# A change to a kernel

A Trainium2 kernel in Tile for eight cores. Each change is traced through the code before it is run; then its result is given, and at the end why.

## The inputs

From the reference program:

~~~python
kernel_name = 'mk_macaron_d2_jaxref_r8_62f761'
~~~

The reference program's inputs, by name, type and shape, before any split over the cores:

~~~text
L0_attn_x: bfloat16 [4, 512, 128]
L0_attn_qkv_w: bfloat16 [3072, 128]
L0_attn_out_w: bfloat16 [128, 1024]
L0_attn_bias_p: bfloat16 [16, 1, 1]
L0_attn_bias_a: bfloat16 [16, 1, 1]
L0_attn_rope_freqs: bfloat16 [32]
L0_ffn_gate_w: bfloat16 [32, 128]
L0_ffn_gate_b: bfloat16 [32]
L0_ffn_w1: bfloat16 [32, 129, 512]
L0_ffn_w2: bfloat16 [32, 513, 128]
L1_attn_Wq: bfloat16 [128, 128]
L1_attn_Wk: bfloat16 [128, 128]
L1_attn_Wv: bfloat16 [128, 128]
L1_attn_Wo: bfloat16 [128, 128]
L1_ffn_w_gate: bfloat16 [352, 128]
L1_ffn_w_up: bfloat16 [352, 128]
L1_ffn_w_down: bfloat16 [128, 352]
~~~

## The kernel

This version passes the check below. Parts that the changes do not touch are left out, as marked.

~~~python
import numpy as np
import concourse.bass as bass
from concourse.replica_groups import get_hbm_peer
from concourse import mybir
BF = mybir.dt.bfloat16
F32 = mybir.dt.float32
FR = mybir.dt.float32r
F16 = mybir.dt.float16
I32 = mybir.dt.int32
A = mybir.AluOpType
AF = mybir.ActivationFunctionType
AX = mybir.AxisListType
G = [list(range(8))]
EPS = 1e-5
MAGIC = 1.5 * 2.0**22
RTIE = 1.0 + 2.0**-21
def input_shard_spec():
    e8 = ("core_a", "core_b", "hbm")
    return {
        "L0_attn_x": (("core_a", "core_b"), None, None),
        "L0_attn_out_w": (None, "hbm"),
        "L0_attn_bias_p": ("hbm", None, None),
# ... lines 23 to 63 left out
def kernel(tc, ins, outs):
    nc = tc.nc
    out = outs[0]
    V, S, T, P = nc.vector, nc.scalar, nc.tensor, nc.gpsimd
# ... lines 68 to 75 left out
    with contextlib.ExitStack() as es:
# ... lines 77 to 81 left out
        def ct(shape, dt, name):
            return cp.tile(shape, dt, name=name)
        mmc = [0]
        def mm_tile(name="mm", dt=F32, slot=None):
            if slot is None:
                slot = mmc[0] % 2
                mmc[0] += 1
            return ps_mm.tile([128, 512 if dt == F32 else 1024], dt, name=name, tag="mm%d" % slot)
        def acc_pair(name):
            return [ps_acc.tile([128, 512], F32, name=name + str(i), tag="acc%d" % i) for i in range(2)]
        def act_tables(set_id, ap):
            S.add_instruction(
                mybir.InstLoadActFuncSet(
                    act_func_set_id=set_id, name=nc.get_next_instruction_name(),
                    ins=[S.lower_ap(ap)], outs=[S.lower_ap(ap)],
                )
            )
        ET = mybir.EngineType
        es.enter_context(tc.manual_schedule(engines={ET.PE, ET.Activation, ET.DVE, ET.Pool}))
        fillers = []
        def F(n=1):
            for _ in range(n):
                if fillers:
                    fillers.pop(0)()
        pos = ct([128, 512], F32, "pos")
        P.iota(pos[:], [[1, 512]], base=0, channel_multiplier=0, allow_small_or_imprecise_dtypes=True)
        dist = wp.tile([128, 896], F32, name="dist", tag="ee", bufs=3)
        P.iota(dist[:], [[1, 896]], base=-384, channel_multiplier=-1, allow_small_or_imprecise_dtypes=True)
        xb = ct([128, 4, 128], BF, "xb")
        nc.sync.dma_start(out=xb[:], in_=ins["L0_attn_x"][0].rearrange("(t p) d -> p t d", p=128))
        cst = ct([128, 516], F32, "cst")
        S.dma_start(out=cst[:], in_=cst_d.ap())
        ident = cst[:, 0:128]
        gwb = ct([32, 128], BF, "gwb")
        nc.sync.dma_start(out=gwb[:], in_=ins["L0_ffn_gate_w"][:, :])
        pa = ct([128, 2, 8], BF, "pa")
        for j, nm_ in enumerate(("L0_attn_bias_p", "L0_attn_bias_a")):
            src = ins[nm_][:, 0, 0]
            nc.sync.dma_start(out=pa[:, j, :], in_=bass.AP(tensor=src.tensor, offset=src.offset, ap=[[0, 128], [1, 8]]))
        frb = ct([128, 1], BF, "frb")
        for i in range(4):
            nc.sync.dma_start(out=frb[32 * i : 32 * i + 32, :], in_=ins["L0_attn_rope_freqs"][:].unsqueeze(1))
        w1 = ins["L0_ffn_w1"]
        w2 = ins["L0_ffn_w2"]
        w1sb = ct([128, 4, 512], BF, "w1sb")
        nc.sync.dma_start(out=w1sb[:], in_=w1[:, 0:128, :].rearrange("e d j -> d e j"))
        b1sb = ct([1, 4, 512], BF, "b1sb")
        nc.sync.dma_start(out=b1sb[:], in_=w1[:, 128:129, :].rearrange("e o j -> o e j"))
        w2sb = ct([128, 4, 4, 128], BF, "w2sb")
        for e in range(4):
            nc.sync.dma_start(out=w2sb[:, e], in_=w2[e, 0:512, :].rearrange("(c j) o -> j c o", j=128))
        b2sb = ct([1, 4, 128], BF, "b2sb")
        nc.sync.dma_start(out=b2sb[:], in_=w2[:, 512:513, :].rearrange("e o j -> o e j"))
        wqkv = ct([128, 3, 4, 128], BF, "wqkv")
        for j in range(3):
            P.dma_start(
                out=wqkv[:, j],
                in_=ins["L0_attn_qkv_w"][bass.ds(half * 512 + j * 1024, 512), :].rearrange("(t p) d -> p t d", p=128),
            )
        owb = ct([128, 4, 128], BF, "owb")
        nc.sync.dma_start(out=owb[:], in_=ins["L0_attn_out_w"][:, :].rearrange("d (t f) -> d t f", f=128))
        augw = ct([2, 2, 2, 128], F16, "augw")
        P.dma_start(
            out=augw[:].rearrange("p j g c -> p (j g c)"), in_=aug_d.ap()[bass.ds(half, 1)].rearrange("a p c -> (a p) c")
        )
        augp = ct([2, 512], F16, "augp")
        nc.sync.dma_start(out=augp[:], in_=augp_d.ap())
        wq1 = ct([128, 2, 64], BF, "wq1")
        nc.sync.dma_start(out=wq1[:, 0, :], in_=ins["L1_attn_Wq"][:, :])
        nc.sync.dma_start(out=wq1[:, 1, :], in_=ins["L1_attn_Wk"][:, :])
        wv1 = ct([128, 64], BF, "wv1")
        nc.sync.dma_start(out=wv1[:], in_=ins["L1_attn_Wv"][:, :])
        wo1b = ct([128, 2, 128], BF, "wo1b")
        P.memset(wo1b[:], 0.0)
        wos = ins["L1_attn_Wo"][:, :]
        for i in range(4):
            for l in range(2):
                nc.sync.dma_start(
                    out=wo1b[16 * i + 8 * l : 16 * i + 8 * l + 8, :, :],
                    in_=wos.rearrange("(g i r) d -> i r g d", i=4, r=8)[i],
                )
        wfb = ct([96, 256], BF, "wfb")
        V.memset(wfb[:], 0.0)
        nc.sync.dma_start(out=wfb[0:44, 0:128], in_=ins["L1_ffn_w_gate"][:, :])
        nc.sync.dma_start(out=wfb[0:44, 128:256], in_=ins["L1_ffn_w_up"][:, :])
        nc.sync.dma_start(out=wfb[64:96, 0:176], in_=ins["L1_ffn_w_down"][:, :].rearrange("o (h j) -> (o h) j", h=2))
        identb = ct([128, 128], BF, "identb")
        P.tensor_copy(identb[:], ident)
        epsc = ct([128, 1], F32, "epsc")
        V.memset(epsc[:], EPS)
        onesz = ct([1, 16], BF, "onesz")
        P.memset(onesz[:], 0.0)
        P.memset(onesz[:, 0:8], 1.0)
        ones8 = ct([1, 8], BF, "ones8")
        P.memset(ones8[:], 1.0)
        hg6 = ct([1, 1], F32, "hg6")
        V.memset(hg6[:], 0.0)
        act_tables(6, hg6[:])
        S.activation(dist[:], dist[:], AF.Abs)
        onesf = ct([128, 128], F32, "onesf")
        V.memset(onesf[:], 1.0)
        pac = ct([128, 3, 8], F32, "pac")
        frq = ct([128, 1], F32, "frq")
        cosT = ct([128, 512], F32, "cosT")
        sinT = ct([128, 512], F32, "sinT")
        Lt = wp.tile([128, 8, 896], F32, name="Lt", tag="lt")
        Et = wp.tile([128, 8, 512], F32, name="Et", tag="every")
        VH = ct([128, 4, 8, 128], FR, "VH")
        wT = ct([128, 3, 512], BF, "wT")
        wR = ct([128, 2, 512], BF, "wR")
        owT = ct([128, 4, 128], F32, "owT")
        ang = wp.tile([128, 512], F32, name="ang", tag="ta", bufs=2)
        nn = wp.tile([128, 512], F32, name="nn", tag="tb", bufs=2)
        RB = 1.5 * 2.0**23
        C1 = 6.28125
        C2 = float(2 * np.pi - C1)
        PI = 3.1415925
        ropes = [
            lambda: V.tensor_copy(frq[:], frb[:]),
            lambda: V.tensor_scalar(ang[:], pos[:], frq[:, 0:1], None, A.mult),
            lambda: V.tensor_scalar(nn[:], ang[:], float(1 / (2 * np.pi)), RB, A.mult, A.add),
            lambda: V.tensor_scalar(nn[:], nn[:], RB, None, A.subtract),
            lambda: V.scalar_tensor_tensor(ang[:], nn[:], -C1, ang[:], A.mult, A.add),
            lambda: V.scalar_tensor_tensor(ang[:], nn[:], -C2, ang[:], A.mult, A.add),
            lambda: V.tensor_scalar(nn[:], ang[:], float(np.pi / 2), float(-2 * np.pi), A.is_gt, A.mult),
            lambda: V.scalar_tensor_tensor(nn[:], ang[:], float(np.pi / 2), nn[:], A.add, A.add),
            lambda: V.tensor_scalar(ang[:], ang[:], PI, -PI, A.min, A.max),
            lambda: V.tensor_scalar(nn[:], nn[:], PI, -PI, A.min, A.max),
        ]
        def R(n):
            for _ in range(n):
                if ropes:
                    ropes.pop(0)()
        def sines():
            act_tables(9, hg6[:])
            S.activation(cosT[:], nn[:], AF.Sin)
            S.activation(sinT[:], ang[:], AF.Sin)
            P.tensor_scalar(sinT[:], sinT[:], cst[:, 256:257], None, A.mult)
        def bias_tables(h0, h1):
            for h in range(h0, h1):
                S.activation(Lt[:, h, :], dist[:], AF.Ln, scale=pac[:, 1, h : h + 1], bias=1.0)
        def bias_factors(h0, h1):
            for h in range(h0, h1):
                S.activation(Et[:, h, :], Lt[:, h, 256:768], AF.Exp, scale=pac[:, 2, h : h + 1])
        def w_transposes(j):
            ps = ps_sc.tile([128, 2048], BF, name="wtp", tag="sc")
            for t in range(4):
                T.transpose(ps[:, t * 128 : t * 128 + 128], wqkv[:, j, t, :] if j < 3 else owb[:, t, :], identb[:])
            if j == 3:
                V.tensor_copy(owT[:].rearrange("p t d -> p (t d)"), ps[:, 0:512])
                return
            V.tensor_copy(wT[:, j, :], ps[:, 0:512])
            if j < 2:
                src = wT[:, j, :].rearrange("p (h two f) -> p h two f", two=2, f=32)
                dst = wR[:, j, :].rearrange("p (h two f) -> p h two f", two=2, f=32)
                P.tensor_copy(dst[:, :, 0, :], src[:, :, 1, :])
                P.tensor_copy(dst[:, :, 1, :], src[:, :, 0, :])
        gs = ct([128, 2], F32, "gs")
        g2 = ct([128, 2], F32, "g2")
        uns = ct([128, 1], F32, "uns")
        unsi = ct([128, 1], I32, "unsi")
        safe8 = ct([128, 1], F32, "safe8")
        def gram(j):
            gp = ps_sc.tile([128, 2, 512], F32, name="gram", tag="sc")[:, 0, :]
            for t in range(4):
                w_ = wT[:, j, t * 128 : t * 128 + 128]
                T.matmul(gp[:, t * 128 : t * 128 + 128], w_, w_, start=True, stop=True)
            gj = wp.tile([128, 512], F32, name="gj", tag="pt", bufs=4)
            S.activation(gj[:], gp, AF.Square, accum_out=gs[:, j : j + 1])
        def gram_flag():
            gp = ps_sc.tile([128, 2, 512], F32, name="gram", tag="sc")[:, 0, :]
            T.matmul(gp[:, 0:2], onesf[:], gs[:], start=True, stop=True)
            V.tensor_copy(g2[:], gp[:, 0:2])
            V.tensor_scalar(uns[:], g2[:, 0:1], g2[:, 1:2], float(30.0**4 / 2.0**16), A.mult, A.is_ge)
            V.tensor_copy(unsi[:], uns[:])
            V.tensor_scalar(safe8[:], uns[:], -0.125, 0.125, A.mult, A.add)
        def bias_params():
            V.tensor_scalar(pac[:, 0:2, :], pa[:], 0.01, None, A.max)
            V.tensor_scalar(pac[:, 2, :], pac[:, 0, :], -1.0, None, A.mult)
            V.tensor_scalar(pac[:, 0, :], pac[:, 0, :], -8.0, None, A.mult)
        x32 = ct([128, 4, 128], F32, "x32")
        V.tensor_copy(x32[:], xb[:])
        def layernorm(x, nt, xn, during=None):
            st = wp.tile([128, nt, 6], F32, name="lnst", tag="lnst")
            mv = wp.tile([128, nt, 2], F32, name="lnmv", tag="lnmv")
            for t in range(nt):
                V.bn_stats(st[:, t, :], x[:, t, :])
            for t in range(nt):
                V.bn_aggr(mv[:, t, :], st[:, t, :])
            rs = wp.tile([128, nt], F32, name="lnrs", tag="lnrs")
            S.activation(rs[:], mv[:, :, 1], AF.Ln, bias=epsc[:, 0:1])
            S.activation(rs[:], rs[:], AF.Exp, scale=-0.5)
            if during:
                during()
            for t in range(nt):
                V.tensor_scalar(xn[:, t, :], x[:, t, :], mv[:, t, 0:1], rs[:, t : t + 1], A.subtract, A.mult)
        def transpose_split(xn, nt, xh, xl):
            ps = mm_tile("xT")
            for t in range(nt):
                T.transpose(ps[:, t * 128 : t * 128 + 128], xn[:, t, :], ident)
            S.copy(xh, ps[:, 0 : nt * 128])
            V.tensor_tensor(xl, ps[:, 0 : nt * 128], xh, A.subtract)
        def transpose_hi(xn, nt, xh):
            ps = mm_tile("xT", slot=1)
            for t in range(nt):
                T.transpose(ps[:, t * 128 : t * 128 + 128], xn[:, t, :], ident)
            S.copy(xh, ps[:, 0 : nt * 128])
            return ps
        def warm_up(n, wu=None):
            if wu is None:
                wu = acc_pair("warm")[0][:]
            for i in range(n):
                T.matmul(wu, wT[:, 0, 0:128], wT[:, i % 3, :], start=True, stop=True)
        def quant(x, nb, np_, dst, floor, tag, xn=None, c=None, gate=None):
            am = wp.tile([np_, nb], F32, name="qam", tag=tag + "am")
            V.tensor_reduce(am[:], x, AX.X, A.max, apply_absolute_value=True)
            yield
            sc = wp.tile([np_, nb], F32, name="qsc", tag=tag + "sc")
            V.tensor_scalar(sc[:], am[:], 1.0 / 6.0, floor, A.mult, A.max)
            yield
            rs = wp.tile([np_, nb], F32, name="qrs", tag=tag + "rs")
            V.tensor_scalar(rs[:], sc[:], RTIE, None, A.mult)
            yield
            V.reciprocal(rs[:], rs[:])
            if gate:
                gate(rs)
            yield
            V.tensor_tensor(xn, x, rs[:].unsqueeze(2).to_broadcast([np_, nb, 16]), A.mult)
            yield
            V.tensor_scalar(c.bitcast(I32), xn.bitcast(I32), 0x7F800000, None, A.bitwise_and)
            yield
            V.tensor_scalar(c, c, 1.0, MAGIC, A.max, A.mult)
            yield
            V.tensor_tensor(xn, xn, c, A.add)
            yield
            V.tensor_tensor(xn, xn, c, A.subtract)
            yield
            V.tensor_tensor(dst, xn, sc[:].unsqueeze(2).to_broadcast([np_, nb, 16]), A.mult)
            yield
        bg = [iter(())]
        def B(n):
            for _ in range(n):
                next(bg[0], None)
        gwT = ct([128, 64], BF, "gwT")
        def prep_gate():
            ps = mm_tile("gwps", BF)
            T.transpose(ps[:, 0:32], gwb[:], identb[0:32, 0:32])
            V.tensor_copy(gwT[:].rearrange("p (l e) -> p l e", l=2), ps[:, 0:32].unsqueeze(1).to_broadcast([128, 2, 32]))
        def moe(xn, xh, xl, idx):
            lg = mm_tile("lg")
            T.matmul(lg[0:64, :], gwT[:], xh, start=True, stop=False)
            T.matmul(lg[0:64, :], gwT[:], xl, start=False, stop=True)
            F()
            v8 = wp.tile([64, 8], F32, name="v8", tag="v8")
            V.max(v8[:], lg[0:64, :])
            nm = wp.tile([64, 1], F32, name="nm", tag="nm")
            V.tensor_scalar(nm[:], v8[:, 0:1], -1.0, None, A.mult)
            ex = wp.tile([64, 512], F32, name="ex", tag="av0", bufs=2)[:]
            sm = wp.tile([64, 1], F32, name="sm", tag="sm")
            S.activation(ex, lg[0:64, :], AF.Exp, bias=nm[:, 0:1], accum_out=sm[:])
            mk = wp.tile([64, 512], F32, name="mk", tag="mk")
            V.tensor_scalar(mk[:], lg[0:64, :], v8[:, 7:8], None, A.is_ge)
            F()
            rs = wp.tile([64, 1], F32, name="mrs", tag="mrs")
            V.reciprocal(rs[:], sm[:])
            M = wp.tile([64, 512], F32, name="M", tag="M")
            V.scalar_tensor_tensor(M[:], ex, rs[:, 0:1], mk[:], A.mult, A.mult)
            R(1)
            mt = mm_tile("mt")
            for t in range(4):
                T.transpose(mt[:, t * 32 : t * 32 + 32], M[0:32, t * 128 : t * 128 + 128], ident[0:32, 0:32])
            MT = wp.tile([128, 4, 32], F32, name="MT", tag="MT")
            V.tensor_copy(MT[:].rearrange("p t e -> p (t e)"), mt[:, 0:128])
            F()
            mg = mm_tile("mg")
            for t in range(4):
                T.matmul(mg[:, 0:32], xn[:, t, :], MT[:, t, :], start=(t == 0), stop=(t == 3))
            ms = wp.tile([128, 8, 4], F32, name="ms", tag="ms")
            V.tensor_copy(ms[:].rearrange("p a b -> p (a b)"), mg[:, 0:32])
            mr = wp.tile([128, 8, 4], F32, name="mr", tag="mr")
            with tc.collective(replica_groups=G, shared_outs=[mr[:]], sems=1, alternate_barrier_sems=True) as cc:
                inc = cc.remote_dma_broadcast_einops(mr[:], ms[:], remote_sem=cc.sems[0], rearrange="R P S F -> S P R F")
                F(2)
                hp = mm_tile("hp")
                for ec in range(16):
                    T.matmul(
                        hp[:, ec * 16 : ec * 16 + 16], b1sb[:, ec // 4, (ec % 4) * 128 : (ec % 4) * 128 + 128], onesz[:],
                        start=(ec == 0), stop=False, skip_group_check=True,
                    )
                cc.wait_inc(cc.sems[0], inc, acquire=[mr[:]])
            mhl = wp.tile([128, 4, 2, 8], F16, name="mhl", tag="mhl")
            mre = mr[:].rearrange("p r e -> p e r")
            V.tensor_copy(mhl[:, :, 0, :], mre)
            V.tensor_tensor(mhl[:, :, 1, :], mre, mhl[:, :, 0, :], A.subtract)
            for ec in range(16):
                e, c = ec // 4, ec % 4
                T.matmul(
                    hp[:, ec * 16 : ec * 16 + 16], w1sb[:, e, c * 128 : c * 128 + 128],
                    mhl[:, e].rearrange("p a b -> p (a b)"), start=False, stop=(ec == 15), skip_group_check=True,
                )
            B(4)
            hs = wp.tile([128, 16, 8], F32, name="hs", tag="hs")
            V.tensor_reduce(hs[:], hp[:, 0:256].rearrange("p (a l r) -> p a r l", l=2, r=8), AX.X, A.add)
            hg = wp.tile([128, 16, 8], F32, name="hg", tag="hg")
            S.activation(hg[:], hs[:], AF.Gelu)
            F()
            act_tables(6, hg6[0:1, 0:1])
            B(2)
            hh = wp.tile([128, 16, 2, 8], F16, name="hh", tag="hh")
            V.tensor_copy(hh[:, :, 0, :], hg[:])
            V.tensor_tensor(hh[:, :, 1, :], hg[:], hh[:, :, 0, :], A.subtract)
            F()
            op = mm_tile("op")
            T.matmul(op[0:16, :], onesz[:], b2sb[:].rearrange("o e d -> o (e d)"), start=True, stop=False, skip_group_check=True)
            for e in range(4):
                for c in range(4):
                    T.matmul(
                        op[0:16, e * 128 : e * 128 + 128], hh[:, e * 4 + c].rearrange("p l r -> p (l r)"), w2sb[:, e, c, :],
                        start=False, stop=(e == 3 and c == 3), skip_group_check=True,
                    )
            osb = wp.tile([16, 512], F32, name="osb", tag="mk")
            V.tensor_copy(osb[:], op[0:16, :])
            oall = wp.tile([64, 128], F32, name="oall", tag="oall")
            with tc.collective(replica_groups=G, shared_outs=[oall[:]], sems=1, alternate_barrier_sems=True) as cc:
                inc = 0
                for l in range(2):
                    inc += cc.remote_dma_broadcast_einops(
                        oall[32 * l : 32 * l + 32, :], osb[8 * l : 8 * l + 8, :], remote_sem=cc.sems[0],
                        rearrange="R S (e d) -> S (R e) d", sizes={"e": 4},
                    )
                B(3)
                F(2)
                cc.wait_inc(cc.sems[0], inc, acquire=[oall[:]])
            return M, oall
        wall = ct([128, 8, 152], F32, "wall")
        wsrc = ct([128, 152], F32, "wsrc")
        def blocks(ap):
            return ap.rearrange("p (b s) -> p b s", s=16)
        def prep_weights():
            wa = wp.tile([128, 2, 512], F32, name="wa", tag="pt", bufs=4)
            wf, wz, wc = wa[0:96, 0, 0:256], wa[0:96, 0, 256:512], wa[0:96, 1, 0:256]
            wn = wa[0:96, 1, 256:512]
            V.tensor_copy(wf, wfb[:])
            V.memset(wsrc[:], 0.0)
            yield
            yield from quant(blocks(wf), 16, 96, blocks(wz), 1e-12, "w", blocks(wn), blocks(wc))
            ps = ps_sc.tile([128, 2, 512], F32, name="wgp", tag="sc")[:, 0, :]
            T.transpose(ps[:, 0:44], wz[0:44, 0:128], ident[0:44, 0:44])
            T.transpose(ps[:, 44:88], wz[0:44, 128:256], ident[0:44, 0:44])
            T.transpose(ps[0:88, 88:120], wz[64:96, 0:88], ident[64:96, 64:96])
            T.transpose(ps[0:88, 120:152], wz[64:96, 88:176], ident[64:96, 64:96])
            yield
            S.copy(wsrc[:, 0:88], ps[:, 0:88])
            S.copy(
                wsrc[0:88, 88:152].rearrange("p (s h o) -> p s h o", s=2, h=2),
                ps[0:88, 88:152].rearrange("p (s o h) -> p s h o", s=2, h=2),
            )
            yield
        bg[0] = prep_weights()
        xn = ct([128, 4, 128], F32, "xn")
        xh = ct([128, 512], F16, "xh")
        xl = ct([128, 512], F16, "xl")
        layernorm(x32, 4, xn)
        bias_params()
        R(1)
        prep_gate()
        transpose_split(xn, 4, xh[:], xl[:])
        bias_tables(0, 2)
        wqp = ct([128, 2, 2, 128], BF, "wqp")
        wo1 = ct([128, 2, 128], F32, "wo1")
        maskb = ct([128, 128], BF, "maskb")
        grp8 = ct([128, 128], FR, "grp8")
        negid = ct([128, 128], FR, "negid")
        def attn1_weights():
            P.tensor_copy(maskb[:], cst[:, 128:256])
            P.tensor_scalar(negid[:], ident, -1.0, None, A.mult)
            P.tensor_copy(grp8[:], cst[:, 260:388])
            P.memset(wqp[:], 0.0)
            for j in range(2):
                for g in range(2):
                    for l in range(3):
                        P.tensor_copy(
                            wqp[:, j, g, :].rearrange("p (i f) -> p i f", f=32)[:, :, 8 * l : 8 * l + 8],
                            wq1[:, j, g * 32 : g * 32 + 32].rearrange("p (i f) -> p i f", f=8),
                        )
            P.tensor_copy(wo1[:], wo1b[:])
        def value_ones():
            for t in range(4):
                P.tensor_copy(VH[:, t, :, 64:128], onesf[:, 0:64].unsqueeze(1).to_broadcast([128, 8, 64]))
        fillers += [
            lambda: (R(1)),
            lambda: (bias_tables(2, 4)),
            lambda: (bias_tables(4, 6), R(3)),
            lambda: (bias_tables(6, 8), act_tables(10, hg6[:]), R(5)),
            lambda: (value_ones()),
            lambda: (sines()),
            lambda: (w_transposes(0), w_transposes(1)),
            lambda: (gram(0), gram(1), w_transposes(2)),
            lambda: (bias_factors(0, 2), gram_flag(), w_transposes(3)),
        ]
        M, oall = moe(xn, xh[:], xl[:], 0)
        attn1_weights()
        yp = mm_tile("yp")
        for t in range(4):
            T.matmul(yp[:, t * 128 : t * 128 + 128], M[:, t * 128 : t * 128 + 128], oall[:], start=True, stop=True)
        xf = x32[:].rearrange("p t d -> p (t d)")
        V.scalar_tensor_tensor(xf, yp[:], 0.5, xf, A.mult, A.add)
        layernorm(x32, 4, xn, lambda: B(2))
        warm_up(10)
        xps = transpose_hi(xn, 4, xh[:])
        bias_factors(2, 4)
        VL = wp.tile([128, 4, 8, 64], FR, name="VL", tag="vl8")
        def project_v(t, vp):
            T.matmul(vp, xh[:, t * 128 : t * 128 + 128], wT[:, 2, :], start=True, stop=False)
            T.matmul(vp, xl[:, t * 128 : t * 128 + 128], wT[:, 2, :], start=False, stop=True)
        def values_high(t, vp):
            S.copy(VH[:, t, :, 0:64], vp.rearrange("p (h f) -> p h f", f=64))
        def values_rest(t, vp):
            T.matmul(vp, negid[:], VH[:, t, :, 0:64], start=False, stop=True, skip_group_check=True)
        def values_low(t, vp):
            S.copy(VL[:, t], vp.rearrange("p (h f) -> p h f", f=64))
        oT = wp.tile([128, 4, 512], F32, name="oT", tag="big8")
        halves = {}
        def project_mm(pr, j, a, slot=0):
            p_ = mm_tile("qa", slot=slot)
            T.matmul(p_[:], (wT, wR)[a][:, j, pr * 128 : pr * 128 + 128], xh[:], start=True, stop=True)
            return p_
        def project_rot(p_, j, a):
            t_ = wp.tile([128, 512], F32, name="ta", tag=("ta", "tb")[a], bufs=2)
            V.tensor_tensor(t_[:], p_[:], (cosT, sinT)[a][:], A.mult)
            if a == 0:
                halves[0] = t_
                return None
            qr = wp.tile([128, 512], FR, name="qr%d" % j, tag="qr%d" % j, bufs=2)
            P.tensor_tensor(qr[:], halves[0][:], t_[:], A.add)
            return qr
        def project(pr, j):
            project_rot(project_mm(pr, j, 0), j, 0)
            return project_rot(project_mm(pr, j, 1), j, 1)
        def attn0(true_max):
            yps = []
            rots = {}
            mrows = {}
            scs = {}
            def row_max(pr):
                q_, k_ = rots[pr]
                if True:
                    mrow = wp.tile([1, 2, 512], F32, name="mrow", tag="rc")
                    mcol = wp.tile([128, 2, 4], F32, name="mcol", tag="mcol")
                    for i in range(2):
                        for t in range(4):
                            sc = ps_sc.tile([128, 2, 512], F32, name="scm", tag="sc")
                            T.matmul(
                                sc[:, 0, :], q_[64 * i : 64 * i + 64, t * 128 : t * 128 + 128], k_[64 * i : 64 * i + 64, :],
                                start=True, stop=True, tile_position=(64 * i, 0),
                            )
                            zz = wp.tile([128, 2, 512], F32, name="zm", tag="ee", bufs=3)
                            V.scalar_tensor_tensor(
                                zz[:, 0, :], Lt[:, 2 * pr + i, 384 - 128 * t : 896 - 128 * t], pac[:, 0, 2 * pr + i : 2 * pr + i + 1],
                                sc[:, 0, :], A.mult, A.add,
                            )
                            V.tensor_reduce(mcol[:, i, t : t + 1], zz[:, 0, :], AX.X, A.max, negate=True)
                            mp = mm_tile("mp", slot=0)
                            T.transpose(mp[0:1, 0:128], mcol[:, i, t : t + 1], ident)
                            V.tensor_copy(mrow[:, i, t * 128 : t * 128 + 128], mp[0:1, 0:128])
                mrows[pr] = mrow
            def scores(pr, kt):
                if kt == 0 and true_max:
                    row_max(pr)
                q_, k_ = rots[pr]
                sc = ps_sc.tile([128, 2, 512], F32, name="sc", tag="sc")
                for i in range(2):
                    T.matmul(
                        sc[:, i, :], k_[64 * i : 64 * i + 64, kt * 128 : kt * 128 + 128], q_[64 * i : 64 * i + 64, :],
                        start=True, stop=not true_max, tile_position=(64 * i, 0), skip_group_check=true_max,
                    )
                    if true_max:
                        T.matmul(sc[:, i, :], onesf[0:1, :], mrows[pr][:, i, :], start=False, stop=True, skip_group_check=True)
                scs[pr, kt] = sc
            def probs(pr, kt, between=None):
                sc = scs[pr, kt]
                zz = wp.tile([128, 2, 512], F32, name="zz", tag="ee", bufs=3)
                pt = wp.tile([128, 2, 512], FR, name="pt", tag="pt", bufs=4)
                if kt == 1 and not true_max:
                    S.activation(zz[:], sc[:], AF.Exp, scale=safe8[:, 0:1])
                    P.tensor_tensor(pt[:], zz[:], Et[:, 2 * pr : 2 * pr + 2, :], A.mult)
                else:
                    for i in range(2):
                        h = 2 * pr + i
                        V.scalar_tensor_tensor(
                            zz[:, i, :], Lt[:, h, 384 - 128 * kt : 896 - 128 * kt], pac[:, 0, h : h + 1], sc[:, i, :], A.mult, A.add
                        )
                    if between:
                        between()
                    S.activation(pt[:], zz[:], AF.Exp, scale=0.125 if true_max else safe8[:, 0:1])
                return pt
            def values(pr, kt, pt, acc, first, last):
                for i in range(2):
                    h = 2 * pr + i
                    T.matmul(acc[i][:], VH[:, kt, h, :], pt[:, i, :], start=first, stop=False, skip_group_check=True)
                    T.matmul(acc[i][0:64, :], VL[:, kt, h, :], pt[:, i, :], start=False, stop=last, skip_group_check=True)
            rcs = {}
            def normalize(pr, acc):
                rc = [wp.tile([64, 2, 256], F32, name="rc", tag=("ta", "tb")[c], bufs=2) for c in range(2)]
                for c in range(2):
                    for i in range(2):
                        S.activation(rc[c][:, i, :], acc[i][64:128, 256 * c : 256 * c + 256], AF.Ln)
                    S.activation(rc[c][:], rc[c][:], AF.Exp, scale=-1.0)
                    for i in range(2):
                        V.tensor_tensor(
                            oT[64 * i : 64 * i + 64, pr, 256 * c : 256 * c + 256],
                            acc[i][0:64, 256 * c : 256 * c + 256], rc[c][:, i, :], A.mult,
                        )
            def evacuate(pr, acc):
                av = [wp.tile([128, 512], F32, name="av", tag="av%d" % i, bufs=2) for i in range(2)]
                S.copy(av[0][:], acc[0][:])
                V.tensor_copy(av[1][:], acc[1][:])
                rcs[pr] = av
            def normalize_ln(pr):
                rc = wp.tile([64, 2, 512], F32, name="rc", tag="rc")
                for i in range(2):
                    S.activation(rc[:, i, :], rcs[pr][i][64:128], AF.Ln)
                rcs[pr] = (rcs[pr], rc)
            def normalize_sb(pr):
                av, rc = rcs[pr]
                S.activation(rc[:], rc[:], AF.Exp, scale=-1.0)
            def normalize_mul(pr):
                av, rc = rcs[pr]
                for i in range(2):
                    (V if i < pr else P).tensor_tensor(
                        oT[64 * i : 64 * i + 64, pr, :], av[i][0:64, :], rc[:, i, :], A.mult
                    )
            def out_proj(pr):
                if not yps:
                    yps.append(mm_tile("yo", slot=1))
                yp = yps[0]
                for t in range(4):
                    T.matmul(
                        yp[:, t * 128 : t * 128 + 128], oT[:, pr, t * 128 : t * 128 + 128], owT[:, pr, :],
                        start=(pr == 0 and t == 0), stop=(pr == 3), skip_group_check=True,
                    )
            if true_max:
                rots[0] = [project(0, j) for j in range(2)]
            else:
                V.tensor_tensor(xl[:], xps[:, 0:512], xh[:], A.subtract)
                rots[0] = []
                first = []
                for j in range(2):
                    p_ = ps_sc.tile([128, 2, 512], F32, name="qa0", tag="sc")
                    for a in range(2):
                        T.matmul(p_[:, a, :], (wT, wR)[a][:, j, 0:128], xh[:], start=True, stop=True)
                    first.append(p_)
                vps = [mm_tile("vp", slot=i)[:] for i in range(2)]
                for f_ in (project_v, values_high, values_rest, values_low):
                    for i, t in enumerate((0, 2)):
                        f_(t, vps[i])
                for j in range(2):
                    t_ = [wp.tile([128, 512], F32, name="ta", tag=("ta", "tb")[a], bufs=2) for a in range(2)]
                    for a in range(2):
                        V.tensor_tensor(t_[a][:], first[j][:, a, :], (cosT, sinT)[a][:], A.mult)
                    qr = wp.tile([128, 512], FR, name="qr%d" % j, tag="qr%d" % j, bufs=2)
                    (P if j == 0 else V).tensor_tensor(qr[:], t_[0][:], t_[1][:], A.add)
                    rots[0].append(qr)
                B(99)
                with tc.collective(
                    replica_groups=G, shared_outs=[wall[:]], sems=1, alternate_barrier_sems=True
                ) as cc:
                    inc = cc.remote_dma_broadcast_einops(wall[:], wsrc[:], remote_sem=cc.sems[0], repeat="R p f -> S p R f")
                    cc.wait_inc(cc.sems[0], inc, acquire=[wall[:]])
            if true_max:
                units = [(pr, kt) for pr in range(4) for kt in range(4)]
                for pr in range(4):
                    acc = acc_pair("acc")
                    for kt in range(4):
                        scores(pr, kt)
                        values(pr, kt, probs(pr, kt), acc, kt == 0, kt == 3)
                    normalize(pr, acc)
                    out_proj(pr)
                    if pr < 3:
                        rots[pr + 1] = [project(pr + 1, j) for j in range(2)]
            else:
                units = [(pr, kt) for pr in range(4) for kt in (1, 0, 2, 3)]
                parts = [(pr, j, a) for pr in range(1, 4) for j in range(2) for a in range(2)]
                pmm = {}
                def part_mm(k):
                    if k < 12:
                        pmm[k] = project_mm(*parts[k], slot=k % 2 if k < 7 else 0)
                def part_rot(k):
                    if k < 12:
                        pr_, j_, a_ = parts[k]
                        q_ = project_rot(pmm[k], j_, a_)
                        if a_ == 1:
                            rots.setdefault(pr_, []).append(q_)
                part_mm(0)
                part_mm(1)
                scores(*units[0])
                scores(*units[1])
                vps = [t_[:] for t_ in acc_pair("vps")]
                pts = {}
                accs = {}
                def do_values(w):
                    pw = w // 4
                    if w % 4 == 0:
                        return
                    if w % 4 == 1:
                        accs[pw] = acc_pair("acc")
                    values(pw, units[w][1], pts[w], accs[pw], w % 4 == 1, w % 4 == 3)
                def first_values(pw):
                    values(pw, 1, pts[4 * pw], accs[pw], False, False)
                early = {0: (0, 1), 1: (2, 3), 2: (4, 5), 3: (6,)}
                for u in range(16):
                    m, pw = u % 4, u // 4
                    def next_first():
                        if u < 15:
                            pts[u + 1] = probs(*units[u + 1])
# ... lines 697 to 740 left out
                    elif u == 1:
                        warm_up(6)
                do_values(15)
                normalize_mul(2)
# ... lines 745 to 748 left out
        ysb = wp.tile([128, 512], F32, name="ysb", tag="ysb")
# ... lines 750 to 753 left out
        def pair_exchange(dst, src, during=None):
            with tc.collective(replica_groups=G, shared_outs=[dst], sems=1, alternate_barrier_sems=True) as cc:
                for arm in tc.SwitchCoreId([ET.Pool], n=128):
                    peer = get_hbm_peer(arm.pa)
                    cc.remote_dma(
                        dst, src, remote_sem=cc.sems[0], pid=peer.peer_pid, routing_id=peer.peer_routing_id,
                        dma_engine_mask=peer.peer_dma_mask,
                    )
                if during:
                    during()
                cc.wait_inc(cc.sems[0], 16, acquire=[dst])
        ypart = wp.tile([128, 512], F32, name="ypart", tag="every")
        pair_exchange(ypart[:], ysb[:], lambda: V.tensor_tensor(xf, xf, ysb[:], A.add))
        V.tensor_tensor(xf, xf, ypart[:], A.add)
        l1b = wp.tile([128, 7168], FR, name="l1b", tag="lt")
        V1 = l1b[:, 0:4096].rearrange("p (t h f) -> p t h f", t=4, f=128)
        grp = l1b[:, 4096:4608].rearrange("p (i f) -> p i f", f=128)
        def attn1_pads():
            zr = wp.tile([128, 512], F32, name="zr", tag="ee", bufs=3)
            P.memset(zr[:], 0.0)
            for i in range(8):
                P.tensor_copy(l1b[:, 512 * i : 512 * i + 512], zr[:])
            b_ = V1[:, 0, 0, 64:80]
            for t in range(4):
                d_ = bass.AP(
                    tensor=b_.tensor, offset=b_.offset + 1024 * t, ap=[list(b_.ap[0]), [512, 2], [144, 4], [1, 16]]
                )
                P.tensor_copy(d_, onesf[:].rearrange("p (g i f) -> p g i f", g=2, f=16))
# ... lines 782 to 795 left out
        def together(gens, lead=0):
            for _ in range(lead):
                next(gens[0], None)
            live = list(gens)
            while live:
                for g_ in list(live):
                    if next(g_, 0) is not None:
                        live.remove(g_)
        def ffn(dst, nw):
            mv, rs, gus, ths = [], [], [None] * 2, [None] * 2
            for t in range(2):
                st = wp.tile([128, 6], F32, name="lnst", tag="lnst%d" % t)
                mv.append(wp.tile([128, 2], F32, name="lnmv", tag="lnmv%d" % t))
                rs.append(wp.tile([128, 1], F32, name="lnrs", tag="lnrs%d" % t))
# ... lines 810 to 813 left out
            act_tables(10, hg6[:])
            warm_up(nw)
            def gate_up(t):
                V.tensor_scalar(xno[:, t, :], xo[:, t, :], mv[t][:, 0:1], rs[t][:], A.subtract, A.mult)
                yield
                xw = wp.tile([128, 3, 128], F32, name="xw", tag="xw%d" % t)
# ... lines 820 to 824 left out
                xqT = wp.tile([128, 128], F32, name="xqTs", tag="xqTs%d" % t)
# ... lines 826 to 829 left out
                gu = ps_sc.tile([128, 2, 512], F32, name="gu", tag="sc")
# ... lines 831 to 833 left out
                th = wp.tile([128, 512], F32, name="th", tag="ta", bufs=2)
# ... lines 835 to 840 left out
            def add(t):
                V.scalar_tensor_tensor(dst[:, t, :], yps[t][:, 0:128], 0.25, xo[:, t, :], A.mult, A.add)
            def gate(t, n):
                def busy(scale):
                    wu = ps_sc.tile([128, 2, 512], F32, name="warm", tag="sc")
                    T.matmul(wu[0:22, 0, 0:128], scale[:], onesf[:], start=True, stop=True)
                    warm_up(n, wu[:, 0, :])
                return busy
            def hidden(t, n):
                gu = gus[t]
                a_ = wp.tile([128, 2, 512], F32, name="ffa", tag="pt", bufs=4)
                b_ = wp.tile([128, 2, 512], F32, name="ffb", tag="pt", bufs=4)
# ... lines 853 to 861 left out
                hqT = wp.tile([128, 512], F32, name="hqTs", tag="tb", bufs=2)
# ... lines 863 to 875 left out
        def warm_scores(n):
            warm_up(n, ps_sc.tile([128, 2, 512], F32, name="warm", tag="sc")[:, 0, :])
# ... lines 878 to 882 left out
        xpart = wp.tile([128, 2, 256], F16, name="xpart", tag="every")
        def own_tokens():
            V.tensor_copy(xh[:, bass.ds(half * 256, 256)], xhl[:, 0, :])
            P.tensor_copy(xl[:, bass.ds(half * 256, 256)], xhl[:, 1, :])
# ... lines 887 to 889 left out
        yT = wp.tile([128, 2, 512], F32, name="yT", tag="vl8")
        qk1 = wp.tile([128, 2, 2, 512], FR, name="qk1", tag="big8")
# ... lines 892 to 898 left out
        for g in range(2):
            pq = ps_sc.tile([128, 2, 512], F32, name="pq", tag="sc")
# ... lines 901 to 905 left out
        def v1_slots(g, l):
            b_ = V1[:, 0, 4 * g, 8 * l : 8 * l + 8]
            return bass.AP(tensor=b_.tensor, offset=b_.offset, ap=[list(b_.ap[0]), [1024, 4], [144, 4], [1, 8]])
        def split(g):
            hq_ = wp.tile([128, 2, 512], FR, name="hq_", tag="pt", bufs=4)
            S.copy(hq_[:], pqs[g][:])
            sq = wp.tile([128, 2, 512], FR, name="sq", tag="pt", bufs=4)
            S.activation(sq[:], hq_[:].bitcast(F32), AF.Square)
            for j in range(2):
                V.scalar_tensor_tensor(
                    qk1[:, g, j, :], hq_[:, j, :].bitcast(F32), cst[:, 257 + j : 258 + j], pqs[g][:, j, :], A.mult, A.add
                )
            return sq
        def norm_max(g, sq, nr, j0, j1):
            for j in range(j0, j1):
                T.matmul(nr[j - j0][:], grp8[:], sq[:, j, :], start=True, stop=True)
            for j in range(j0, j1):
                V.tensor_reduce(nmx[:, g, j : j + 1], nr[j - j0][:], AX.X, A.max)
        def unsafe_a(g):
            V.tensor_tensor(un1[:, g : g + 1], nmx[:, g, 0:1], nmx[:, g, 1:2], A.mult)
            V.tensor_scalar(un1[:, g : g + 1], un1[:, g : g + 1], 8.0 * 60.0**2, None, A.is_ge)
        def unsafe_b(g):
            fp_ = mm_tile("fp", slot=0)
            T.matmul(fp_[:, 0:1], onesf[:], un1[:, g : g + 1], start=True, stop=True)
            V.tensor_scalar(safe1[:, g : g + 1], fp_[:, 0:1], 0.5, IR8, A.is_lt, A.mult)
            V.tensor_copy(un2[:, g : g + 1], fp_[:, 0:1])
# ... lines 932 to 936 left out
        def scores1(g, kt, hs):
            q0 = kt * 128
            n = 512 - q0
            sc = ps_sc.tile([128, 2, 512], F32, name="sc1", tag="sc")
# ... lines 941 to 956 left out
        def values_in(l):
            for g in range(2):
                if l == 0:
                    S.copy(v1_slots(g, 0), vsrc[g])
                else:
                    V.tensor_tensor(v1_slots(g, 1), vsrc[g], v1_slots(g, 0).bitcast(F32), A.subtract)
        warm_up(3, mm_tile("warm", slot=0))
        unsafe_b(0)
        sq1 = split(1)
        values_in(0)
        values_in(1)
        def attn1(fast):
            zp = []
            def values(aa, g, kt, hs, p1):
                q0 = kt * 128
                for a, i in enumerate(hs):
                    T.matmul(
                        aa[g][:, q0:512], V1[:, kt, g * 4 + i, :], p1[:, a, :],
                        start=(kt == 0 and i == 0), stop=(kt == 3 and i == 3), skip_group_check=True,
                    )
            def normalize(g, aa, c0, c1):
                rc = wp.tile([64, 512], F32, name="rc1", tag=("ta", "tb")[c0 // 256], bufs=2)[:, c0:c1]
                S.activation(rc, aa[g][64:128, c0:c1], AF.Ln)
                S.activation(rc, rc, AF.Exp, scale=-1.0)
                V.tensor_tensor(yT[0:64, g, c0:c1], aa[g][0:64, c0:c1], rc, A.mult)
            def out_proj(g, t0, t1):
                if not zp:
                    zp.append(mm_tile("z1", slot=1))
                for t in range(t0, t1):
                    T.matmul(
                        zp[0][:, t * 128 : t * 128 + 128], yT[0:64, g, t * 128 : t * 128 + 128], wo1[0:64, g, :],
                        start=(g == 0 and t == 0), stop=(g == 1), skip_group_check=True,
                    )
            sq_ = [first1 if fast else scores1(*units1[0])]
            if fast:
                warm_up(5)
            sq_.append(scores1(*units1[1]))
            aa = acc_pair("aa")
            prev = None
            for u, (g, kt, hs) in enumerate(units1):
                n = 512 - kt * 128
                pl = sq_.pop(0)
                pt = wp.tile([128, 2, 512], FR, name="p1", tag="ee", bufs=3)
# ... lines 1000 to 1007 left out
                if fast and u in (1, 2, 3, 4, 6, 7, 8, 9, 10, 11, 12, 13):
                    warm_up(2 if u in (1, 2, 8, 9) else 1, spare)
                if fast and u in (1, 2):
                    norm_max(1, sq1, [mm_tile("nr1", slot=0)], u - 1, u)
# ... lines 1012 to 1031 left out
        def subtract_max():
            mpad = wp.tile([128, 4, 128], F32, name="mpad", tag="ta", bufs=2)
            for g in range(2):
                V.memset(mpad[:], 0.0)
                for i in range(4):
                    for t in range(4):
                        n = t * 128 + 128
                        sc = ps_sc.tile([128, 2, 512], F32, name="scm", tag="sc")
# ... lines 1040 to 1049 left out
                mh = wp.tile([128, 512], FR, name="mh", tag="tb", bufs=2)
                S.copy(mh[:], mp[:])
                ml = wp.tile([128, 512], FR, name="ml", tag="tb", bufs=2)
                V.scalar_tensor_tensor(ml[:], mh[:].bitcast(F32), cst[:, 259:260], mp[:], A.mult, A.add)
                V.tensor_tensor(qk1[:, g, 0, :], qk1[:, g, 0, :].bitcast(F32), ml[:].bitcast(F32), A.add)
        zo = wp.tile([128, 2, 128], F32, name="zo", tag="ex")
        zw = wp.tile([128, 2, 128], F32, name="zw", tag="mk")
# ... lines 1057 to 1061 left out
        zpart = wp.tile([128, 256], F32, name="zpart", tag="every")
# ... lines 1063 to 1068 left out
        oall_ = wp.tile([128, 8, 256], BF, name="oall_", tag="every")
# ... lines 1070 to 1079 left out
~~~

## The check

Each version is built for the chip and then run in the instruction-level simulator with its race detector on. The run must end, and the outputs must be finite and agree with the reference within bounds. A version can fail by a data race, a semaphore race, a deadlock, NaN or inf, wrong values, a read of memory that it has not written, or a refusal by the build. The simulator fills memory that was never written with NaN and refuses most reads of bytes that still belong to an earlier tile. Tile gives a tile its slot at its first write; tiles of one tag take their slots in the order in which the code first writes them, while other ready work may be reordered; a deadlock over slots is found when the kernel is built.

## Change 1, to the kernel above

~~~diff
--- before.py
+++ after.py
@@ -362,6 +362,8 @@
             with tc.collective(replica_groups=G, shared_outs=[mr[:]], sems=1, alternate_barrier_sems=True) as cc:
                 inc = cc.remote_dma_broadcast_einops(mr[:], ms[:], remote_sem=cc.sems[0], rearrange="R P S F -> S P R F")
                 F(2)
+                if idx:
+                    warm_up(3)
                 hp = mm_tile("hp")
                 for ec in range(16):
                     T.matmul(
@@ -379,6 +381,8 @@
                     hp[:, ec * 16 : ec * 16 + 16], w1sb[:, e, c * 128 : c * 128 + 128],
                     mhl[:, e].rearrange("p a b -> p (a b)"), start=False, stop=(ec == 15), skip_group_check=True,
                 )
+            if idx:
+                warm_up(2)
             B(4)
             hs = wp.tile([128, 16, 8], F32, name="hs", tag="hs")
             V.tensor_reduce(hs[:], hp[:, 0:256].rearrange("p (a l r) -> p a r l", l=2, r=8), AX.X, A.add)
@@ -410,6 +414,7 @@
                         rearrange="R S (e d) -> S (R e) d", sizes={"e": 4},
                     )
                 B(3)
+                warm_up(5)
                 F(2)
                 cc.wait_inc(cc.sems[0], inc, acquire=[oall[:]])
             return M, oall
@@ -487,7 +492,7 @@
         xf = x32[:].rearrange("p t d -> p (t d)")
         V.scalar_tensor_tensor(xf, yp[:], 0.5, xf, A.mult, A.add)
         layernorm(x32, 4, xn, lambda: B(2))
-        warm_up(10)
+        warm_up(8)
         xps = transpose_hi(xn, 4, xh[:])
         bias_factors(2, 4)
         VL = wp.tile([128, 4, 8, 64], FR, name="VL", tag="vl8")
~~~

### Trace

1. The diff, hunk by hunk.
 - First collective of `moe`: `if idx: warm_up(3)` after `F(2)`. It reads `wT` and writes one PSUM tile of tag `acc0`.
 - After the `w1sb` matmuls: `if idx: warm_up(2)`, same tile kinds.
 - Second collective: an unconditional `warm_up(5)` between `B(3)` and `F(2)`.
 - After the post-MoE layernorm: `warm_up(10)` becomes `warm_up(8)`.
 No semaphore, index or SBUF tile is added.

2. Hunk 1. `idx` is 0 in the printed call `moe(xn, xh[:], xl[:], 0)`, so nothing is emitted there. In a later call with nonzero `idx`, `warm_up(3)` reads `wT[:, 0]`, `wT[:, 1]` and `wT[:, 2]`. `wT` comes from `ct`, a tile of its own name, and all three parts are filled by `w_transposes(0..2)` in the first call's fillers if those drain there (counted in step 5). The call site of the second `moe` is in left-out lines. Does the open `hp` group suffer? `hp` is created after the warm-up, in an `mm` tag, while the warm-up writes an `acc0` tile. Two live tiles do not share a bank, so the `first_mm` clear stays off `hp`.

3. Hunk 2. `warm_up(2)` stands after the last `hp` matmul with `stop=(ec == 15)`. It reads `wT[:, 0]` and `wT[:, 1]`, emits nothing for `idx` 0, and lands in `acc0`. The Trainium skill's PSUM page says `first_mm` clears bits, not data, and only in its own bank and quadrants, so the following `V.tensor_reduce(hs[:], hp...)` reads intact sums. Closed.

4. Hunk 3, operands. `warm_up(5)` has no `idx` guard. With `wu` None it calls `acc_pair("warm")[0][:]`, a [128, 512] F32 tile, which is one 2 KiB bank. Each trip is `T.matmul(wu, wT[:, 0, 0:128], wT[:, i % 3, :], start=True, stop=True)`: BF stationary 128 by 128 and BF moving 128 by 512, legal for TensorE. The trips are:
 - i=0 reads `wT[:, 0, :]`
 - i=1 reads `wT[:, 1, :]`
 - i=2 reads `wT[:, 2, :]`
 - i=3 reads `wT[:, 0, :]`
 - i=4 reads `wT[:, 1, :]`
 The second tile of the pair is never written and so takes no slot.

5. Have all three parts of `wT` been written by then in the first call? The only printed writer is `V.tensor_copy(wT[:, j, :], ps[:, 0:512])` in `w_transposes(j)`, called from `fillers`. Numbering them 0 to 8 and counting pops in `moe`:
 - `F()` after the `lg` matmuls pops 0, `R(1)`.
 - `F()` after `mk` pops 1, `bias_tables(2, 4)`.
 - `F()` after `MT` pops 2.
 - `F(2)` in the first collective pops 3 and 4, ending with `value_ones()`.
 - `F()` after Gelu pops 5, `sines()`.
 - `F()` after `hh` pops 6, `(w_transposes(0), w_transposes(1))`.
 - `F(2)` in the second collective pops 7, `(gram(0), gram(1), w_transposes(2))`, and 8.
 The new call comes before that last `F(2)`. At that point `wT[:, 0]` and `wT[:, 1]` are written, and `wT[:, 2]` is not.

6. Could something else fill `wT[:, 2]` or defer the read? `B(3)` only advances `prep_weights`, which writes `wsrc` and the quantiser's scratch. The Pool copies in `w_transposes` write `wR`. `es.enter_context(tc.manual_schedule(engines={ET.PE, ...}))` covers TensorE, so scheduling is not left free to move the matmul behind the later transposes. Tile by itself draws no dependency to a writer traced afterwards; that copy becomes a write after the read. Thus trip i=2 reads 512 BF columns on 128 partitions that were never written, on every schedule.

7. Does it matter that `wu` is thrown away? The result in the `acc0` bank has no reader, and the next `start=True` matmul overwrites it, so no NaN need reach an output from here. The read itself is still of bytes filled with NaN, which the check fails.

8. Hunk 4. `warm_up(8)` runs after `moe` returned, when fillers 7 and 8 have been popped, so all of `wT` is written. Dropping two trips removes no reader or wait. The `acc0` slot is reused after the earlier warm tile, whose matmuls are on the same engine. Closed.

9. Weighing: the idx-guarded calls and the shortened warm-up show no fault in the printed lines. The unguarded `warm_up(5)` is certain at its third trip in the first `moe`: the moving operand `wT[:, 2, :]` precedes its only writer by one filler. The forecast is a read of never-written memory, with NaN on the way as a lesser alternative label.

Verdict before the run: it reads memory that it has not written, or goes out of bounds (chance of passing: 3 in 100).

### Result

The version read memory that it had not written, or went out of bounds.

~~~text
concourse.bass_interp.WorkerFailure: Worker process crashed during simulation: 1 (exit code 1), 2 (exit code 1), 3 (exit code 1), 5 (exit code 1), 6 (exit code 1), 7 (exit code 1), 8 (exit code 1)
Worker 1 raised RuntimeError: Attempt to read data for sbuf tensor wT_199 (id: 38) accessed memory that's uninitialized
(The other workers' errors are in this exception's `raised`, and on stderr.)
~~~

## Trying a fix

Steps 5 and 6 found it: "wT_199" is `wT`, and trip i=2 of the unguarded `warm_up(5)` reads `wT[:, 2, :]` one filler before its writer. The cut message prints only worker 1's error. The warm-up must follow filler 7, so it goes behind `F(2)`, still before `cc.wait_inc`.

~~~diff
--- before.py
+++ after.py
@@ -415,6 +415,6 @@
                     )
                 B(3)
+                F(2)
                 warm_up(5)
-                F(2)
                 cc.wait_inc(cc.sems[0], inc, acquire=[oall[:]])
             return M, oall
~~~

After `F(2)` fillers 7 and 8 have run, so all three parts of `wT` are traced as written and Tile makes each trip wait for its copy. The five matmuls still write only an `acc0` tile, and the open `ps_sc` tiles of the fillers are untouched. The remaining risk is the second `moe`, where the idx-guarded warm-ups meet `acc0` tiles of left-out lines; likely their readers are traced earlier, so no slot deadlock is expected. Chance of passing: 93 in 100.

The patched version passed the check.

The pass confirms that the read ahead of its writer was the fault. The patch cures it: the writer is now traced first. It was not run on a chip. It gives up warm-up work ahead of fillers 7 and 8: the five matmuls now queue behind theirs on TensorE. The forecast's remark on the second `moe` guesses at left-out lines. The idx-guarded hunks were not tested alone.

## Why change 1 failed

Unless the kernel adds the dependency itself, Tile makes a read in straight code wait only for a writer traced before it; one traced later becomes a write after the read, even where the result is discarded. This follows from program order in the code. Before the change, the loop first ran at `warm_up(10)`, after `moe` had returned and all its fillers had been popped.

On a chip (not run) the matmul would stream stale bytes into a warm-up bank. No printed line reads that result, and a later `start=True` overwrites it, so only the checker objects.

The trace in hindsight. The forecast was right. Step 5 decided it with its pop count, and step 6 holds too: no other printed line fills that part. Step 8 contains a slip: "Dropping two trips removes no reader" is wrong, since `warm_up(8)` removes two matmuls that read `wT`; this is harmless. Step 2 left the second `moe` call open because its lines are left out; the patched version shows only that the guarded warm-ups, with the rest of the kernel, fail no check.

To carry over. When a dummy matmul is placed ahead of queued filler work, count the filler pops before it and check that each slice its index reaches, here `i % 3`, has its writer traced before the read, even if the result is discarded.
